# A change to a kernel

A Trainium2 kernel in raw Bass. Each change is traced through the code before it is run; then its result is given, and at the end why.

## The inputs

From the reference program:

~~~python
kernel_name = 'mk_gnn_resnorm_d1_gnn_r32_4e9b6c'
_drawn_inputs = setup_inputs
def setup_inputs(seed: int=0):
    np.random.seed(seed)
    _w = jnp.asarray
    def _rec_inputs():
        import jax
        import jax.numpy as jnp
        _gk = jax.random.key(seed)
        x = -0.000202 + 1 * jax.random.normal(jax.random.fold_in(_gk, 1), (3125, 128), jnp.float32)
        _s = jax.random.randint(jax.random.fold_in(_gk, 2), (25000,), 0, 3125, jnp.int32)
        _d = jax.random.randint(jax.random.fold_in(_gk, 3), (25000,), 0, 3125, jnp.int32)
        _loop = jnp.arange(3125, dtype=jnp.int32)
        src = jnp.concatenate([_s, _d, _loop])
        dst = jnp.concatenate([_d, _s, _loop])
        _o = jnp.argsort(dst, stable=True)
        src = src[_o]
        dst = dst[_o]
        edge_attr_128 = -8.513e-05 + 0.999844 * jax.random.normal(jax.random.fold_in(_gk, 12), (53125, 128), jnp.float32)
        return (x, src, dst, edge_attr_128)
    x, src, dst, edge_attr_128 = _rec_inputs()
    def _L0_gnn_setup():
        import jax, jax.numpy as jnp
        import numpy as np
        N_NODES = 50000
        N_EDGES = 20000
        EMB = 128
        BN_EPS = 1e-05
        key = jax.random.key(seed)
        ks = jax.random.split(key, 8)
        node_feat = jax.random.normal(ks[0], (N_NODES, EMB), dtype=jnp.float32)
        edge_feat = jax.random.normal(ks[1], (N_EDGES, EMB), dtype=jnp.float32)
        src = jax.random.randint(ks[2], (N_EDGES,), 0, N_NODES, dtype=jnp.int64)
        dst = jax.random.randint(ks[3], (N_EDGES,), 0, N_NODES, dtype=jnp.int64)
        eps = jnp.zeros((1,), dtype=jnp.float32)
        W1 = jax.random.normal(ks[4], (EMB, 2 * EMB), dtype=jnp.float32) * (1.0 / np.sqrt(EMB))
        b1 = jnp.zeros((2 * EMB,), dtype=jnp.float32)
        gamma = jnp.ones((2 * EMB,), dtype=jnp.float32)
        beta = jnp.zeros((2 * EMB,), dtype=jnp.float32)
        W2 = jax.random.normal(ks[5], (2 * EMB, EMB), dtype=jnp.float32) * (1.0 / np.sqrt(2 * EMB))
        b2 = jnp.zeros((EMB,), dtype=jnp.float32)
        return {'node_feat': node_feat, 'edge_feat': edge_feat, 'src': src, 'dst': dst, 'eps': eps, 'W1': W1, 'b1': b1, 'gamma': gamma, 'beta': beta, 'W2': W2, 'b2': b2}
    _L0_gnn_all = _L0_gnn_setup()
    _L0_gnn_in = {k: v for k, v in _L0_gnn_all.items() if k in ('eps', 'W1', 'b1', 'gamma', 'beta', 'W2', 'b2')}
    del _L0_gnn_all
    return {'x': x, 'src': src, 'dst': dst, 'edge_attr_128': edge_attr_128, 'L0_gnn_eps': _L0_gnn_in['eps'], 'L0_gnn_W1': _L0_gnn_in['W1'], 'L0_gnn_b1': _L0_gnn_in['b1'], 'L0_gnn_gamma': _L0_gnn_in['gamma'], 'L0_gnn_beta': _L0_gnn_in['beta'], 'L0_gnn_W2': _L0_gnn_in['W2'], 'L0_gnn_b2': _L0_gnn_in['b2']}
def setup_inputs(seed=0):
    import zlib
    import numpy as np
    out = dict(_drawn_inputs(seed))
    spreads = {'L0_gnn_b1': (0.0, 0.1),
     'L0_gnn_gamma': (1.0, 0.2),
     'L0_gnn_beta': (0.0, 0.1),
     'L0_gnn_b2': (0.0, 0.1)}
    factors = {}
    for name, (base, spread) in spreads.items():
        noise = np.random.default_rng([zlib.crc32(name.encode()), seed]).standard_normal(out[name].shape)
        drawn = base * np.exp(spread * noise) if base else spread * noise
        out[name] = jnp.asarray(drawn.astype(out[name].dtype))
    for name, factor in factors.items():
        out[name] = (out[name] * factor).astype(out[name].dtype)
    return out
~~~

## The kernel

This version passes the check below. Parts that the changes do not touch are left out, as marked.

~~~python
import itertools
from contextlib import ExitStack
import numpy as np
import concourse.bass as bass
from concourse import mybir
ALU = mybir.AluOpType
ACT = mybir.ActivationFunctionType
AX_X = mybir.AxisListType.X
F32 = mybir.dt.float32
F16 = mybir.dt.float16
BF16 = mybir.dt.bfloat16
I32 = mybir.dt.int32
P = 128
BANK = 512
LN_EPS = 1e-5
BN_EPS = 1e-5
ROWS = 2
GROUP = P * ROWS
WIN = 20
WIN_A = 12
FROM_B = 5
WIN_B = 15
GROUPS_C = 158
BLOCKS_C = (12, 12, 17, 25, 30, 30, 22, 10)
CHUNK = 2
CHUNKS = 4
SLOTS = 7
BATCH = 4
BATCHES = 3
CARRY = 8
RING_K = 8
AHEAD = 4
BANKS_C = 3
ACC = 3
SUMS = 5
BANKS_S = 3
LAG = 2
SETTLE = 2
MARGIN = 30
SPARE = 72
LOADS = 16
PAD = 8192
PARTS = 3
FIRST = 17
SLOTS_W = (2, 6, 10, 14, 18)
SUMMED = (0, 1, 2, 3)
SPLITS_W = (19, 22, 26)
RESTS_W = (8, 11, 14, 17)
ROWS_W = (4, 7, 10, 13, 16, 20)
COLUMNS_W = (4, 22, 26, 50, 56, 62)
SCALES_W = (7, 31, 35, 58, 64, 70)
STAGES_G = (16, 48, 96)
STAGES_W = (6, 33, 54)
W_LISTS = 4
W_CLAMP = 2
W_TESTS = 72
PORT = 14
BATCHES_G = 2
KEEP = 0
KEEP_FROM = 0
ROUNDS = 16
SUM = 670
COUNT = 750
KEPT = 0
HITS = 2280
HITS_W = 16
GAP = 6
GATHER_FIRST = 20000
ACT_FROM = 5
FILL_HEAD = 14
FILLS = ((6, 2), (9, 1))
LOAD_0 = 16
def lay_out(inputs):
    x, src, dst, edge = (np.asarray(inputs[name]) for name in ("x", "src", "dst", "edge_attr_128"))
    n, d = x.shape
    e = src.shape[0]
    nt, g = -(-n // P), -(-e // GROUP)
    def listed(v):
        return np.pad(v, (0, g * GROUP - e), mode="edge").reshape(g, ROWS, P).transpose(2, 0, 1).reshape(P, g * ROWS)
    def spread(v):
        return np.broadcast_to(v, (P, v.shape[0]))
    heads = np.concatenate([listed(dst)[:, :ROWS * FIRST], listed(src)[:, :ROWS * FIRST], spread(dst[::GROUP][:FIRST])], axis=1)
    rows = np.pad(x, ((0, nt * P - n), (0, 0))).reshape(nt, P, d).transpose(1, 0, 2).reshape(P, nt * d)
    edges = np.pad(edge, ((0, g * GROUP - e), (0, 0))).reshape(g, ROWS, P, d).transpose(2, 0, 1, 3).reshape(P, g * ROWS * d)
    laid = {"x": x, "x_columns": x.T, "x_rows": rows, "src_lists": listed(src), "dst_lists": listed(dst),
            "dst_firsts": dst[::GROUP], "head_lists": heads, "edge_lists": edges}
    for name in ("L0_gnn_eps", "L0_gnn_W1", "L0_gnn_b1", "L0_gnn_gamma", "L0_gnn_beta", "L0_gnn_W2", "L0_gnn_b2"):
        laid[name] = np.asarray(inputs[name])
    return {name: np.ascontiguousarray(v) for name, v in laid.items()}
def gnn_layer(nc, E, x, xt, xp, src, dst, starts, heads, edge, eps, w1, b1, gamma, beta, w2, b2, out):
    N, D = x.shape
    H = w1.shape[1]
    HH = H // P
    NT = -(-N // P)
    NL = N - (NT - 1) * P
    NB = -(-N // BANK)
    G = -(-E // GROUP)
    GL = E - (G - 1) * GROUP
    T = G * ROWS
    GC = GROUPS_C
    NG = G - GC
    F = len(BLOCKS_C)
    ENDS = [sum(BLOCKS_C[:f + 1]) for f in range(F)]
    def nominal(g):
        return g * GROUP * N // E
    STARTS = [0] + [2 * ((nominal(g) - MARGIN) // 2) for g in ENDS[:-1]]
    CNT = 2 * -(-(nominal(GC - 1) + 1 + MARGIN + WIN) // 2)
    SIZES = [hi - lo for lo, hi in zip(STARTS, STARTS[1:] + [CNT])]
    KEYS_A = NT * WIN_A
    KEYS_B = NT * WIN_B
    KEYS_E = KEYS_B + KEYS_B % 2
    KEYS = NT * WIN
    UNITS = NT * PARTS
    def spans(c_at):
        return [c_at[g - 1] + SETTLE for g in ENDS[:-1]] + [G]
    def share(ready, w):
        for f in range(F - 1):
            if ready[f] <= w < ready[f + 1]:
                n, i = ready[f + 1] - ready[f], w - ready[f]
                return f, UNITS * i // n, UNITS * (i + 1) // n
        return 0, 0, 0
    def arrange():
        order = [(w + 1) * NG // G > w * NG // G for w in range(G)]
        total = 0
        for _ in range(ROUNDS):
            ready = spans([w for w in range(G) if not order[w]])
            step = (total - GATHER_FIRST) / (NG - 1)
            old, now, m, n, order = order, 0, 0, 0, []
            for w in range(G):
                if total:
                    gathered = n < NG - 1 and (m == GC or now >= GATHER_FIRST + n * step) or w == G - 1
                else:
                    gathered = old[w]
                f, u0, u1 = share(ready, w)
                own = SUM if gathered else SUM + COUNT + KEPT * (KEEP_FROM <= m < KEEP)
                now += max(own, HITS * (w < HITS_W)) + (u1 - u0) * (SIZES[f] + GAP)
                order.append(gathered)
                m, n = m + (not gathered), n + gathered
            total = now
        return order
    IN_WINDOW = arrange()
    C_AT = [w for w in range(G) if not IN_WINDOW[w]]
    G_AT = [w for w in range(G) if IN_WINDOW[w]]
    C_OF = {w: m for m, w in enumerate(C_AT)}
    G_OF = {w: n for n, w in enumerate(G_AT)}
    READY = spans(C_AT)
    def units(w):
        return share(READY, w)
    ROW_PIECES = [(t, t + 4) for t in range(0, NT - 5, 4)] + [(NT - 5, NT - 3), (NT - 3, NT - 1), (NT - 1, NT)]
    EARLY = STARTS[-1] // BANK
    KB = -(-GC // CARRY)
    assert D == P and H == HH * P and 0 < GL and GC % 2 == 0 and ENDS[-1] == GC and BANK == 4 * P
    assert KEYS <= BANK and max(SIZES) <= BANK and C_AT[0] == 0 and G_AT[-1] == G - 1 and GC % CHUNK == 0
    assert NG > SLOTS and 4 * (NB - 1) + 1 == NT
    def width(b):
        return min(BANK, N - b * BANK)
    def rows_of(t):
        return NL if t == NT - 1 else P
    out_v = out.rearrange("p (t d) -> p t d", d=D)
    with ExitStack() as ctx:
        def sb(name, shape, dt=F32):
            return ctx.enter_context(nc.sbuf_tensor(name, shape, dt))
        def sem(name):
            return ctx.enter_context(nc.semaphore(name))
        big = sb("big", [P, NT * CNT // 2])
        at = [0]
        def part(n):
            v = big[:, at[0]:at[0] + n]
            at[0] += n
            assert at[0] <= NT * CNT // 2
            return v
        cnt = big[:, :].bitcast(F16).rearrange("p (t n) -> p t n", t=NT)
        hT = part(HH * N).rearrange("p (h n) -> p h n", h=HH)
        oN = part(NT * D).rearrange("p (t d) -> p t d", d=D)
        hit_all = part(NB * BANK).rearrange("p (b n) -> p b n", b=NB)
        msg = part(ROWS * D).rearrange("p (j d) -> p j d", d=D)
        grow = part(ROWS * D).rearrange("p (j d) -> p j d", d=D)
        iota_n = part(BANK)
        zeros = part(P)
        dcol = part(T)
        rl = part(2 * BANK).rearrange("p (a n) -> p a n", a=2)
        bst = part(HH * NB * 6).rearrange("p (h b s) -> p h b s", h=HH, b=NB)
        lst = part(NT * 6).rearrange("p (t s) -> p t s", s=6)
        lag = part(NT * 2).rearrange("p (t s) -> p t s", s=2)
        lsd, lrs, lnb = (part(NT) for _ in range(3))
        bag = part(HH * 2).rearrange("p (h s) -> p h s", s=2)
        sd, rsd, scl, ms, sft = (part(HH) for _ in range(5))
        def corner(i, n):
            end = ((NT - i) * CNT - SPARE) // 2
            return big[:, end - n:end]
        LAP = E // N
        LAPS = -(-G // LAP)
        assert E == N * LAP and GROUP % LAP * (LAP - 1) < LAP
        dst_l = corner(0, T).bitcast(I32)
        src_l = corner(1, GC * ROWS).bitcast(I32)
        hi = corner(2, GC * ROWS).bitcast(I32)
        starts_l = corner(3, G).bitcast(I32)
        heads_l = corner(11, (2 * ROWS + 1) * FIRST).bitcast(I32)
        dst_h, src_h = (heads_l[:, i * ROWS * FIRST:(i + 1) * ROWS * FIRST] for i in range(2))
        starts_h = heads_l[:, 2 * ROWS * FIRST:]
        same = corner(4, GC)
        gap = corner(5, G - 1)
        past = corner(6, GC)
        least_first, most_first = (corner(i, LAPS * LAP)[0:1, :].bitcast(I32) for i in (7, 8))
        strays = corner(9, G)[0:1, :]
        minus = corner(10, P // 2).bitcast(BF16)
        CORNER = next(m for m in range(GC) if nominal(m) + MARGIN + WIN > CNT - SPARE - 2 * (T + 1))
        xN = sb("xN", [P, NT, D])
        xr = sb("xr", [P, NT, D])
        x3_room = sb("x3_room", [P, NT * D // 2])
        x3 = x3_room[:, :].bitcast(BF16).rearrange("p (t d) -> p t d", d=D)
        aggT = sb("aggT", [P, N + WIN])
        w1_sb = sb("w1_sb", [P, H])
        w2_sb = sb("w2_sb", [P, HH, D])
        col = sb("col", [P, 3, HH])
        ones = sb("ones", [P, P])
        ident = sb("ident", [P, P])
        iota_w = sb("iota_w", [P, ROWS, WIN_B])
        iota_k = sb("iota_k", [P, KEYS_A], F16)
        iota_b = sb("iota_b", [P, KEYS_E], F16)
        iota_c = sb("iota_c", [P, CARRY, NT], F16)
        pads = sb("pads", [P, ROWS])
        b2_l = sb("b2_l", [P, D])
        eps_1 = sb("eps_1", [P, 2])
# ... lines 225 to 229 left out
        TESTS = 10
# ... lines 231 to 239 left out
        ebuf = sb("ebuf", [P, CHUNKS, CHUNK, ROWS * D])
        egat = sb("egat", [P, SLOTS, ROWS * D])
        hit_c = sb("hit_c", [P, BATCHES, BATCH * ROWS, WIN_B])
        hit_g = sb("hit_g", [P, BATCHES_G, BATCH * ROWS, WIN_B])
        hit_k = sb("hit_k", [P, RING_K, KEYS_A + KEYS_E], F16)
        hit_l = sb("hit_l", [P, RING_K, ROWS, P], F16)
        hit_n = sb("hit_n", [P, 2, CARRY, NT], F16)
        tick = sb("tick", [P, 2])
        epsc = sb("epsc", [P, 2])
        warm = sb("warm", [1, 1])
        ps = ctx.enter_context(nc.psum_tensor("ps", [P, 8, BANK], F32))
        def sum_of(w):
            at = w % 2 * BANK // 2
            return ps[:, SUMS + w // 2 % BANKS_S, at:at + WIN]
# ... lines 254 to 339 left out
        rows_written = sem("rows_written")
        slot_gathered = [sem(f"slot_gathered{k}") for k in range(SLOTS)]
        chunk_loaded = [sem(f"chunk_loaded{a}") for a in range(CHUNKS)]
        slot_loaded = [sem(f"slot_loaded{k}") for k in range(SLOTS)]
        def upper(v):
            return v.bitcast(BF16).rearrange("p t (d two) -> p t d two", two=2)[:, :, :, 1]
        block = ctx.enter_context(nc.Block())
        edge_g = edge.rearrange("p (g c) -> p g c", c=ROWS * D)
        def pieces(b):
            return 4 * b, min(4 * b + 4, NT)
        def columns_of(g):
            return max(0, nominal(g) - MARGIN) // BANK, min(N - 1, nominal(g) + MARGIN + WIN) // BANK
        early_g = columns_of(GC)[0]
        T_ORDER = [0] + [b for i in range(NB) for b in (early_g + i, 1 + i) if (b < NB if b >= early_g else b == 1 + i)]
        T_ORDER = list(dict.fromkeys(T_ORDER))
        X_AT = list(ROWS_W)
        T_AT = list(COLUMNS_W)
        SCALE_AT = list(SCALES_W)
        SLOT_AT = list(SLOTS_W)
        CHUNK_AT = [CHUNK * c - (5 if c < 12 else 6 if c == 12 else 7) for c in range(3, GC // CHUNK)]
        W_WEIGHTS = 40
        assert len(SLOT_AT) == SLOTS - 2 and len(set(CHUNK_AT)) == len(CHUNK_AT)
        SUM_B = list(SUMMED)
        SPLIT_B = [b for b in range(NB) if b not in SUM_B]
        SPLIT_AT = list(SPLITS_W)
        REST_AT = list(RESTS_W)
        LAST_AT = [w + 2 for w in REST_AT]
        def store_of(w):
            return next(m for m in range(GC) if C_AT[m] >= w)
        assert len(SPLIT_AT) == len(SPLIT_B) and len(REST_AT) == len(SUM_B) and G % 2 == 0 and LAG == 2 and len(T_AT) == len(SCALE_AT) == len(X_AT) == NB - 1 and CHUNKS == 4
        STAGES = list(STAGES_G) + [GC]
        def stage_of(g):
            return next(k for k, end in enumerate(STAGES) if g < end)
        assert all(width(b) == BANK for b in SUM_B) and LAST_AT[-1] < READY[1]
        def load_from(g):
            return 0 if g < LOAD_0 else max(LOAD_0, g - g % LOADS)
        def load_to(g):
            return LOAD_0 if g < LOAD_0 else min(g - g % LOADS + LOADS, GC)
        assert G_AT[0] > 1 and W_CLAMP < min(G_AT[0], C_AT[LOADS]) + LAG
        def light(w):
            return w in G_OF or C_OF[w] % BATCH == BATCH - 1
        def lights(w, n):
            return list(itertools.islice((v for v in range(w, G) if light(v)), n))
        PLACES_AT, CARRY_AT, KEYS_AT = zip(*(lights(w, 3) for w in STAGES_W))
        TEST_AT = lights(W_TESTS, 15)[::2]
        ADD_AT = [next(w for w in range(READY[f] + 1, G) if light(w)) for f in range(1, F - 1)] + [G + 1]
        W_LAST = W_TESTS - 2
        assert FIRST == STAGES[0] + 1 and STAGES[0] == LOADS == LOAD_0
        assert W_LISTS + 1 < G_AT[0]
        TEST_F = next(f for f in range(1, F) if READY[f] + 8 > TEST_AT[-1])
        W_WORST = READY[TEST_F] + 8
        W_SHARED = W_WORST + 4
        assert TEST_AT[-1] < W_WORST and W_SHARED + 2 < READY[TEST_F + 1]
        assert TEST_AT[-1] + LAG < C_AT[CORNER] and W_LISTS < PLACES_AT[0] and KEYS_AT[-1] < W_TESTS
        @block.sync
        def _(sp):
            sp.dma_start(heads_l, heads).then_inc(heads_loaded, 16)
            def rows_piece(b):
                t0, t1 = pieces(b)
                sp.dma_start(xN[:, t0:t1, :], xp[:, t0 * D:t1 * D].rearrange("p (t d) -> p t d", d=D)).then_inc(x_loaded[b], 16)
            def columns_piece(b):
                v = slice(b * BANK, b * BANK + width(b))
                sp.dma_start(aggT[:, v], xt[:, v]).then_inc(columns_loaded[b], 16)
            def chunk(c):
                sp.dma_start(ebuf[:, c % CHUNKS, :, :],
                             edge_g[:, c * CHUNK:(c + 1) * CHUNK, :]).then_inc(chunk_loaded[c % CHUNKS], 16)
            def slot(n):
                sp.dma_start(egat[:, n % SLOTS, :], edge_g[:, GC + n, :]).then_inc(slot_loaded[n % SLOTS], 16)
            chunk(0)
            slot(0)
# ... lines 410 to 418 left out
            for w in range(G):
# ... lines 420 to 428 left out
                if w in G_OF:
                    if G_OF[w] + SLOTS < NG:
                        sp.wait_ge(window_summed, w + 1)
                        slot(G_OF[w] + SLOTS)
                elif C_OF[w] in CHUNK_AT:
                    sp.wait_ge(window_summed, w + 1)
# ... lines 435 to 445 left out
                def group(g):
                    sp.dma_start(ebuf[:, 0, 0, :], edge_g[:, g, :]).then_inc(gen_edges_loaded, 16)
# ... lines 448 to 469 left out
        def _(pool):
# ... lines 471 to 486 left out
            def gather(to, ix, op=ALU.bypass):
                pool.sem_inc(gather_released, 1)
                return nc.gpsimd.indirect_dma_start(to, None, x[:, :], bass.IndirectOffsetOnAxis(ap=ix, axis=0),
                                                    compute_op=op)
            pool.wait_ge(sources_loaded, 16)
            for n in range(NG):
                k = n % SLOTS
                pool.wait_ge(slot_loaded[k], 16 * (n // SLOTS) + 16)
                for j in range(ROWS):
                    m = n * ROWS + j
# ... lines 497 to 526 left out
            def scale_x(b, scaled):
                v = aggT[:, b * BANK:b * BANK + width(b)]
                nc.scalar.activation(v, v, ACT.Copy, scale=eps_1[:, 1:2]).then_inc(scaled, 1)
            def store(made, stored):
                for n in range(NB * HH):
                    b, h = n // HH, n % HH
                    act.wait_ge(made, n + 1)
                    nc.scalar.activation(hT[:, h, b * BANK:b * BANK + width(b)], ps[:, n % BANKS_C, 0:width(b)],
                                         ACT.Identity, bias=col[:, 0, h:h + 1]).then_inc(stored, 1)
# ... lines 536 to 588 left out
            def deviation(a):
                t0, t1 = ROW_PIECES[a]
                r = rows_of(t1 - 1)
                act.wait_ge(row_moments_made, t1)
                nc.scalar.activation(lsd[0:r, t0:t1], lag[0:r, t0:t1, 1], ACT.Sqrt,
                                     bias=epsc[0:r, 1:2]).then_inc(row_deviations_made, 1)
            def normalise(a):
                t0, t1 = ROW_PIECES[a]
                r = rows_of(t1 - 1)
                act.wait_ge(row_shifts_made, a + 1)
                for t in range(t0, t1):
                    k = (t - t0) * D
                    nc.scalar.activation(oN[0:r, t, :], ps[0:r, (a + 4) % 8, k:k + D], ACT.Identity,
                                         scale=lrs[0:r, t:t + 1], bias=lnb[0:r, t:t + 1]).then_inc(rows_normalised, 1)
# ... lines 603 to 609 left out
        def _(pe):
            def fill(bank, n, v=iota_b[:, :]):
                for _ in range(n):
                    nc.tensor.matmul(ps[:, bank, 0:KEYS_B], v[:, 0:P], v[:, 0:KEYS_B], start=True, stop=True,
                                     skip_group_check=True)
            pe.wait_ge(head_filler_made, 1)
            fill(0, FILL_HEAD, hit_k[:, RING_K - 1, :])
            pe.wait_ge(iotas_made, 3)
            def sum_rest(i):
                b = SUM_B[i]
                t0, t1 = pieces(b)
                pe.wait_ge(x_loaded[b], 16)
                if i == 0:
                    pe.wait_ge(minus_made, 1)
                if i > 0:
                    pe.wait_ge(x_last_stored, i)
                nc.tensor.matmul(ps[:, ACC + 1, :], ident[:, :], xN[:, t0:t1, :].rearrange("p t d -> p (t d)"),
                                 start=True, stop=False, skip_group_check=True)
                nc.tensor.matmul(ps[:, ACC + 1, :].rearrange("p (t d) -> p t d", d=D), minus, upper(xN[:, t0:t1, :]),
                                 start=False, stop=False, skip_group_check=True).then_inc(x_rest_summed, 1)
            def sum_last(i):
                t0, t1 = pieces(SUM_B[i])
                pe.wait_ge(x_rest_stored, i + 1)
                nc.tensor.matmul(ps[:, ACC + 1, :].rearrange("p (t d) -> p t d", d=D), minus, upper(xr[:, t0:t1, :]),
                                 start=False, stop=True, skip_group_check=True).then_inc(x_last_summed, 1)
            def hidden(n0, n1, complete, made, stored):
                for n in range(n0, n1):
                    b, h = n // HH, n % HH
                    pe.wait_ge(complete, b + 1)
                    if n >= BANKS_C:
                        pe.wait_ge(stored, n - BANKS_C + 1)
                    nc.tensor.matmul(ps[:, n % BANKS_C, 0:width(b)], w1_sb[:, h * P:(h + 1) * P],
                                     aggT[:, b * BANK:b * BANK + width(b)], start=True,
                                     stop=True).then_inc(made, 1)
# ... lines 644 to 664 left out
            def edge_sum(w, j, rows_v, hits_v):
                c0, n = (0, WIN_A) if j == 0 else (FROM_B, WIN_B)
                last = nc.tensor.matmul(sum_of(w)[:, c0:c0 + n], rows_v[:, j * D:(j + 1) * D], hits_v[:, 0:n],
                                        start=(w % 2 == 0 and j == 0), stop=(j == ROWS - 1),
                                        skip_group_check=True)
                if j == ROWS - 1:
                    last.then_inc(window_summed, 1)
            def counted(m):
                return ps[:, m % BANKS_C, 0:KEYS].rearrange("p (t n) -> p t n", n=WIN)
            def counts_a(m):
# ... lines 675 to 678 left out
                if m > 0:
                    if (m - 1) % CARRY == 0:
                        pe.wait_ge(carry_hits_made, (m - 1) // CARRY + 1)
                    nc.tensor.matmul(counted(m)[:, :, 0], hit_l[:, (m - 1) % RING_K, 1, :],
                                     hit_n[:, (m - 1) // CARRY % 2, (m - 1) % CARRY, :], start=True, stop=False,
                                     skip_group_check=True)
                nc.tensor.matmul(counted(m)[:, :, 0:WIN_A], hit_l[:, m % RING_K, 0, :],
                                 hit_k[:, m % RING_K, 0:KEYS_A].rearrange("p (t n) -> p t n", n=WIN_A),
                                 start=(m == 0), stop=False, skip_group_check=True)
            def counts_b(m):
                nc.tensor.matmul(counted(m)[:, :, FROM_B:WIN], hit_l[:, m % RING_K, 1, :],
                                 hit_k[:, m % RING_K, KEYS_A:KEYS_A + KEYS_B].rearrange("p (t n) -> p t n", n=WIN_B),
                                 start=False, stop=True, skip_group_check=True).then_inc(counts_made, 1)
            for w in range(G):
# ... lines 693 to 697 left out
                if w in G_OF:
                    n = G_OF[w]
                    k = n % SLOTS
                    if n % BATCH == 0:
                        pe.wait_ge(slot_hits_made, n // BATCH + 1)
                    pe.wait_ge(slot_gathered[k], 32 * (n // SLOTS) + 32)
                    rows_v = egat[:, k, :]
                    hits = hit_g[:, n // BATCH % BATCHES_G, :, :]
# ... lines 706 to 739 left out
            def preload(a0, a1):
                for a in range(a0, a1):
                    t0, t1 = ROW_PIECES[a]
                    r = rows_of(t1 - 1)
                    nc.tensor.matmul(ps[0:r, (a + 4) % 8, 0:(t1 - t0) * D], ident[0:r, 0:r],
                                     xN[0:r, t0:t1, :].rearrange("p t d -> p (t d)"), start=True, stop=False,
                                     skip_group_check=True)
            def products():
                for a, (t0, t1) in enumerate(ROW_PIECES):
                    b = t0 // 4
                    pe.wait_ge(relu_half0_made, b + 1 + max(0, b + 1 - ACT_FROM))
                    pe.wait_ge(relu_half1_made, min(b + 1, ACT_FROM))
                    for t in range(t0, t1):
                        r = rows_of(t)
                        k = (t - t0) * P
                        for h in range(HH):
                            last = nc.tensor.matmul(ps[0:r, (a + 4) % 8, k:k + D], hT[:, h, t * P:t * P + r], w2_sb[:, h, :],
                                                    start=False, stop=(h == HH - 1), skip_group_check=True)
                    last.then_inc(rows_made, 1)
# ... lines 759 to 792 left out
        def _(dve):
            nc.vector.memset(hit_k[:, RING_K - 1, :], 1.0).then_inc(head_filler_made, 1)
            nc.vector.memset(epsc[:, 0:1], BN_EPS).then_inc(bounds_made, 1)
            nc.vector.memset(epsc[:, 1:2], LN_EPS).then_inc(bounds_made, 1)
            nc.vector.memset(aggT[:, N:N + WIN], 0.0).then_inc(bounds_made, 1)
            nc.vector.memset(over[:, :], -1.0).then_inc(bounds_made, 1)
            for k, v in enumerate((WIN_A - 1, WIN - 1, WIN, -1, 0, 0, FROM_B)):
                nc.vector.memset(limit[:, k:k + 1], float(v)).then_inc(bounds_made, 1)
            dst_g = dst_l.rearrange("p (g t) -> p g t", t=ROWS)
            src_g = src_l.rearrange("p (g t) -> p g t", t=ROWS)
            rel_g = rel[:, :].rearrange("p (g t) -> p g t", t=ROWS)
            hi_g = hi.rearrange("p (g t) -> p g t", t=ROWS)
            dst_hg = dst_h.rearrange("p (g t) -> p g t", t=ROWS)
            src_hg = src_h.rearrange("p (g t) -> p g t", t=ROWS)
            key_g = key[:, :, :].rearrange("p (g t) two -> p g t two", t=ROWS)
            lo_g = lo[:, :, :].rearrange("p (g t) two -> p g t two", t=ROWS)
            def nearness(g0, g1, made=rel_made):
                n = g1 - g0
                ends, firsts_p = (dst_g, starts_l) if g0 else (dst_hg, starts_h)
                nc.vector.tensor_tensor(rel_g[:, g0:g1, :], ends[:, g0:g1, :],
                                        firsts_p[:, g0:g1].unsqueeze(2).to_broadcast([P, n, ROWS]),
                                        ALU.subtract).then_inc(made, 1)
            def stage_places(k):
                g0, g1 = ([0] + STAGES)[k:k + 2]
                nearness(g0, g1)
                nc.vector.tensor_scalar(hi_g[:, g0:g1, :], (src_g if g0 else src_hg)[:, g0:g1, :], 7, None,
                                        ALU.arith_shift_right).then_inc(places_made, 1)
            def stage_keys(k):
                g0, g1 = ([0] + STAGES)[k:k + 2]
                n = g1 - g0
                dve.wait_ge(places_made, k + 1)
                dve.wait_ge(rel_made, k + 1)
                for t, span in ((0, WIN_A), (1, WIN_B)):
                    nc.vector.scalar_tensor_tensor(out=key_g[:, g0:g1, t, :], in0=hi_g[:, g0:g1, t].unsqueeze(2).to_broadcast([P, n, 2]),
                                                   scalar=float(span), in1=rel_g[:, g0:g1, t].unsqueeze(2).to_broadcast([P, n, 2]),
                                                   op0=ALU.mult, op1=ALU.add).then_inc(key_made, 1)
                nc.vector.scalar_tensor_tensor(out=lo[:, ROWS * g0:ROWS * g1, :],
                                               in0=hi[:, ROWS * g0:ROWS * g1].unsqueeze(2).to_broadcast([P, ROWS * n, 2]),
                                               scalar=float(-P),
                                               in1=(src_l if g0 else src_h)[:, ROWS * g0:ROWS * g1].unsqueeze(2).to_broadcast([P, ROWS * n, 2]),
                                               op0=ALU.mult, op1=ALU.add).then_inc(lo_made, 1)
            def stage_carry(k):
                g0, g1 = ([0] + STAGES)[k:k + 2]
                dve.wait_ge(places_made, k + 1)
                ends, firsts_p = (dst_g, starts_l) if g0 else (dst_hg, starts_h)
                nc.vector.tensor_tensor(same[:, g0:g1], ends[:, g0:g1, 1], firsts_p[:, g0 + 1:g1 + 1],
                                        ALU.is_equal).then_inc(same_made, 1)
                dve.wait_ge(same_made, k + 1)
                nc.vector.scalar_tensor_tensor(out=carry[:, g0:g1], in0=hi_g[:, g0:g1, 1], scalar=1.0, in1=same[:, g0:g1],
                                               op0=ALU.add, op1=ALU.mult).then_inc(carry_made, 1)
            def clamp(v, g0, g1, done):
                low = firsts[:, g0:g1]
                nc.vector.tensor_tensor(low, v, least_first[:, g0:g1], ALU.max).then_inc(lows_made, 1)
                dve.wait_ge(lows_made, done + 1)
                nc.vector.tensor_tensor(low, low, most_first[:, g0:g1], ALU.min).then_inc(lows_made, 1)
            rel_s = rel[:, :].rearrange("p (g t) -> p t g", t=ROWS)
            def find(k, v, op):
                nc.vector.tensor_reduce(found[:, k:k + 1], v, AX_X, op).then_inc(tests_made, 1)
            def find_first_rows():
                dve.wait_ge(rel_made, len(STAGES))
                dve.wait_ge(rel_gathered_made, 1)
                find(0, rel_s[:, 0, :], ALU.max)
                find(5, rel_s[:, 0, :], ALU.min)
            def find_second_rows():
                find(1, rel_s[:, 1, :], ALU.max)
                find(6, rel_s[:, 1, :], ALU.min)
            def find_gaps():
                nc.vector.tensor_tensor(gap, starts_l[:, 1:G], starts_l[:, 0:G - 1], ALU.subtract).then_inc(tests_made, 1)
                dve.wait_ge(tests_made, 5)
                find(2, gap, ALU.max)
            def find_past(t, done):
                dve.wait_ge(tests_made, done)
                nc.vector.tensor_tensor(past, rel_s[:, t, 0:GC], gap[:, 0:GC], ALU.subtract).then_inc(tests_made, 1)
                dve.wait_ge(tests_made, done + 1)
                find(3 + t, past, ALU.max)
            def find_strays():
                dve.wait_ge(lows_made, 4)
                nc.vector.tensor_tensor(strays, starts_l[0:1, :], firsts[:, :], ALU.not_equal).then_inc(tests_made, 1)
                dve.wait_ge(bounds_made, 11)
                dve.wait_ge(tests_made, 11)
                nc.vector.tensor_reduce(over[0:1, 7:8], strays, AX_X, ALU.max).then_inc(tests_made, 1)
                nc.vector.tensor_copy(over[0:1, 8:9], starts_l[0:1, 0:1]).then_inc(tests_made, 1)
            def find_worst():
                nc.vector.tensor_tensor(over[:, 0:5], found[:, 0:5], limit[:, 0:5], ALU.subtract).then_inc(tests_made, 1)
                nc.vector.tensor_tensor(over[:, 5:7], limit[:, 5:7], found[:, 5:7], ALU.subtract).then_inc(tests_made, 1)
                dve.wait_ge(tests_made, 15)
                nc.vector.tensor_reduce(over[:, TESTS:TESTS + 1], over[:, 0:TESTS], AX_X, ALU.max).then_inc(worst_found, 1)
                dve.wait_ge(worst_found, 1)
                nc.vector.tensor_scalar(over[:, TESTS + 1:TESTS + 2], over[:, TESTS:TESTS + 1], 0.5, None,
                                        ALU.is_gt).then_inc(worst_found, 1)
            def hits(r, n, to):
                near = r.rearrange("p (g t) -> p g t", t=ROWS).unsqueeze(3).to_broadcast([P, n, ROWS, WIN_B])
                return nc.vector.tensor_tensor(to[:, 0:n * ROWS, :].rearrange("p (g t) c -> p g t c", t=ROWS),
                                               iota_w[:, :, :].unsqueeze(1).to_broadcast([P, n, ROWS, WIN_B]), near, ALU.is_equal)
            def hits_c(b):
                if b >= BATCHES:
                    dve.wait_ge(window_summed, C_AT[BATCH * (b - BATCHES + 1) - 1] + 1)
                n = min(BATCH, GC - b * BATCH)
                dve.wait_ge(rel_made, stage_of(b * BATCH + n - 1) + 1)
                hits(rel[:, ROWS * b * BATCH:ROWS * (b * BATCH + n)], n, hit_c[:, b % BATCHES, :, :]).then_inc(chunk_hits_made, 1)
            def hits_g(b):
                if b >= BATCHES_G:
                    dve.wait_ge(window_summed, G_AT[BATCH * (b - BATCHES_G + 1) - 1] + 1)
                g = GC + b * BATCH
                n = min(BATCH, G - 1 - g)
                if n:
                    last = hits(rel[:, ROWS * g:ROWS * (g + n)], n, hit_g[:, b % BATCHES_G, :, :])
                if g + BATCH >= G:
                    dve.wait_ge(last_made, 2)
                    last = hits(rel_last[:, :], 1, hit_g[:, b % BATCHES_G, n * ROWS:, :])
                last.then_inc(slot_hits_made, 1)
            def hits_k(m):
                r = m % RING_K
                if m == RING_K - 2:
                    dve.wait_ge(window_summed, 1)
                if m >= RING_K:
                    dve.wait_ge(counts_made, m - RING_K + 3)
                if m in [0] + STAGES[:-1]:
                    dve.wait_ge(key_made, 2 * stage_of(m) + 2)
                    dve.wait_ge(lo_made, stage_of(m) + 1)
                def pairs(v):
                    return v.rearrange("p (n two) -> p n two", two=2)
                keys = key[:, 2 * m:2 * m + 4, :].rearrange("p (g j) two -> p g j two", j=ROWS)
                nc.vector.tensor_tensor(hit_k[:, r:r + 2, 0:KEYS_A].rearrange("p g (n two) -> p g n two", two=2),
                                        pairs(iota_k[:, 0:KEYS_A]).unsqueeze(1).to_broadcast([P, 2, KEYS_A // 2, 2]),
                                        keys[:, :, 0, :].unsqueeze(2).to_broadcast([P, 2, KEYS_A // 2, 2]),
                                        ALU.is_equal).then_inc(first_keys_made, 1)
                if m < PORT:
                    dve.wait_ge(first_keys_made, m // 2 + 1)
                nc.vector.tensor_tensor(hit_k[:, r:r + 2, KEYS_A:KEYS_A + KEYS_E].rearrange("p g (n two) -> p g n two", two=2),
                                        pairs(iota_b[:, :]).unsqueeze(1).to_broadcast([P, 2, KEYS_E // 2, 2]),
                                        keys[:, :, 1, :].unsqueeze(2).to_broadcast([P, 2, KEYS_E // 2, 2]),
                                        ALU.is_equal)
                nc.vector.tensor_tensor(hit_l[:, r:r + 2, :, :].rearrange("p g j (n two) -> p (g j) n two", two=2),
                                        pairs(iota_k[:, 0:P]).unsqueeze(1).to_broadcast([P, 2 * ROWS, P // 2, 2]),
                                        lo[:, 2 * m:2 * m + 4, :].unsqueeze(2).to_broadcast([P, 2 * ROWS, P // 2, 2]),
                                        ALU.is_equal).then_inc(key_hits_made, 2)
            def hits_n(b):
                if b >= 2:
                    dve.wait_ge(counts_made, CARRY * (b - 1) + 1)
                n = min(CARRY, GC - b * CARRY)
                dve.wait_ge(carry_made, stage_of(b * CARRY + n - 1) + 1)
                k = carry[:, b * CARRY:b * CARRY + n]
                nc.vector.tensor_tensor(hit_n[:, b % 2, 0:n, :], iota_c[:, 0:n, :],
                                        k.unsqueeze(2).to_broadcast([P, n, NT]), ALU.is_equal
                                        ).then_inc(carry_hits_made, 1)
            def rest(b):
                t0, t1 = pieces(b)
                dve.wait_ge(x_loaded[b], 16)
                nc.vector.tensor_tensor(xr[:, t0:t1, :], xN[:, t0:t1, :], upper(xN[:, t0:t1, :]),
                                        ALU.subtract).then_inc(x_rest_made, 1)
            def part_3(b):
                t0, t1 = pieces(b)
                v = xr[:, t0:t1, :]
                dve.wait_ge(x_rest_made, SPLIT_B.index(b) + 1)
                nc.vector.tensor_tensor(x3[:, t0:t1, :], v, upper(v), ALU.subtract).then_inc(x_last_made, 1)
            def add_block(f, done):
                dve.wait_ge(block_multiplied, f + 1)
                dve.wait_ge(window_added, done)
                v = aggT[:, STARTS[f]:STARTS[f] + SIZES[f]]
                nc.vector.tensor_tensor(v, v, ps[:, ACC + f % 2, 0:SIZES[f]], ALU.add).then_inc(block_added, 1)
            dve.wait_ge(constants_made, 2)
            nc.vector.tensor_scalar(ident[:, :], ident[:, :], 0.0, None, ALU.is_equal).then_inc(ident_made, 1)
            dve.wait_ge(ident_made, 1)
            nc.vector.tensor_scalar(minus, ident[:, :], -1.0, None, ALU.mult).then_inc(minus_made, 1)
            dve.wait_ge(heads_loaded, 16)
            stage_places(0)
            dve.wait_ge(bands_made, 2)
            dve.wait_ge(iotas_made, 4)
            hits_c(0)
            stage_keys(0)
            hits_k(0)
            clamp(starts_h[0:1, 0:LOADS], 0, LOADS, 0)
            stage_carry(0)
            hits_n(0)
            hits_k(2)
            for w in range(G + LAG):
                for v in (w - LAG - 1, w - LAG) if w > LAG and (w - LAG) % 2 == 1 else ():
                    if v in C_OF:
                        g = C_OF[v]
                        n = g - load_from(g)
                        if n == 0:
                            dve.wait_ge(lows_made, 2 if g < LOADS else 4)
                            regs_c = [dve.alloc_register(f"first_c{g}_{i}") for i in range(load_to(g) - g)]
                            dve.load(regs_c, firsts[0:1, g:g + len(regs_c)])
                            lows_c = [nc.snap(r, donate=True, min_val=0, max_val=N - 1) for r in regs_c]
                        first = lows_c[n]
                    else:
                        g = GC + G_OF[v]
                        n = g % LOADS
                        if n == 0 or G_OF[v] == 0:
                            dve.wait_ge(lows_made, 4)
                            regs_g = [dve.alloc_register(f"first_g{g}_{i}") for i in range(LOADS)]
                            dve.load(regs_g, firsts[0:1, g - n:g - n + LOADS])
                            lows_g = [nc.snap(r, donate=True, min_val=0, max_val=N - 1) for r in regs_g]
                        first = lows_g[n]
                    b0, b1 = columns_of(g)
                    if v < 4 * NB or b0 != b1:
                        dve.wait_ge(x_scaled, max(T_ORDER.index(b) for b in range(b0, b1 + 1)) + 1)
                    if v % 2 == 0:
                        dve.wait_ge(window_summed, v + 2)
                    if v > 0:
                        dve.wait_ge(window_added, v)
                    to = aggT[:, bass.ds(first, WIN)]
                    nc.vector.tensor_tensor(to, to, sum_of(v), ALU.add).then_inc(window_added, 1)
                if w in C_OF:
                    m = C_OF[w]
                    if m % 2 == 0 and m + AHEAD < GC:
                        hits_k(m + AHEAD)
                    if m % BATCH == 1 and m + BATCH - 1 < GC:
                        hits_c(m // BATCH + 1)
                    if m % CARRY == 2 and m // CARRY + 1 < KB:
                        hits_n(m // CARRY + 1)
                elif w in G_OF and G_OF[w] % BATCH == 1 and G_OF[w] + BATCH - 1 < NG:
                    hits_g(G_OF[w] // BATCH + 1)
                if w in PLACES_AT:
                    stage_places(PLACES_AT.index(w) + 1)
                if w in CARRY_AT:
                    stage_carry(CARRY_AT.index(w) + 1)
                if w in KEYS_AT:
                    stage_keys(KEYS_AT.index(w) + 1)
                if w == W_LISTS:
                    dve.wait_ge(lists_loaded, 48)
                    nearness(GC, G, rel_gathered_made)
                if w == W_LISTS + 1:
                    dve.wait_ge(rel_gathered_made, 1)
                    hits_g(0)
                if w == W_CLAMP:
                    dve.wait_ge(firsts_loaded, 16)
                    clamp(firsts[:, LOADS:G], LOADS, G, 2)
                if w in SPLIT_AT:
                    rest(SPLIT_B[SPLIT_AT.index(w)])
                if w - 1 in SPLIT_AT:
                    part_3(SPLIT_B[SPLIT_AT.index(w - 1)])
                if w == W_LAST:
                    dve.wait_ge(constants_made, 1)
                    nc.vector.tensor_scalar(pads[:, :], pads[:, :], float(GL), float(-PAD), ALU.is_ge,
                                            ALU.mult).then_inc(last_made, 1)
                    dve.wait_ge(last_made, 1)
                    nc.vector.tensor_tensor(rel_last[:, :], rel[:, T - ROWS:T], pads[:, :], ALU.add).then_inc(last_made, 1)
                if w == TEST_AT[0]:
                    find_first_rows()
                if w == TEST_AT[1]:
                    find_second_rows()
                if w == TEST_AT[2]:
                    find_gaps()
                if w == TEST_AT[3]:
                    find_past(0, 6)
                if w == TEST_AT[4]:
                    find_past(1, 8)
                if w == TEST_AT[5]:
                    find_strays()
                if w == TEST_AT[6]:
                    find_worst()
                if w == TEST_AT[7]:
                    nc.vector.memset(cnt[:, :, CNT - SPARE:CNT], 0.0).then_inc(spare_zeroed, 1)
                if w == W_SHARED:
                    dve.wait_ge(worst_shared, 1)
                    nc.vector.tensor_scalar(wide[:, :], ps[:, ACC + (TEST_F + 1) % 2, 0:1], 0.5, None,
                                            ALU.is_gt).then_inc(wide_made, 1)
                    dve.wait_ge(wide_made, 1)
                    nc.vector.memset(tick[:, 0:1], 0.0).then_inc(path_known, 1)
                if w in ADD_AT:
                    add_block(ADD_AT.index(w), (w - LAG + 1) // 2 * 2)
                    if w == ADD_AT[F - 2]:
                        dve.wait_ge(block_added, F - 1)
                        nc.vector.memset(tick[:, 1:2], 0.0).then_inc(sums_complete, EARLY)
            def hidden_stats(stored):
                for n in range(NB * HH):
                    b, h = n // HH, n % HH
                    dve.wait_ge(stored, n + 1)
                    nc.vector.bn_stats(bst[:, h, b, :],
                                       hT[:, h, b * BANK:b * BANK + width(b)]).then_inc(hidden_stats_made, 1)
            def last_sums():
                add_block(F - 1, G)
                dve.wait_ge(block_added, F)
                nc.vector.memset(tick[:, 0:1], 0.0).then_inc(sums_complete, NB - EARLY)
            dve.wait_ge(path_known, 1)
            flag = dve.value_load(wide[0:1, 0:1], min_val=0, max_val=1)
            with dve.If(flag == 0):
                last_sums()
                hidden_stats(hidden_stored)
            with dve.Else():
                last_sums()
                dve.wait_ge(gen_lists_loaded, 32)
                nc.vector.memset(zeros, 0.0).then_inc(gen_zeros_made, 1)
                nc.vector.tensor_copy(dcol, dst_again).then_inc(gen_columns_made, 1)
                dve.wait_ge(gen_columns_made, 1)
                nc.vector.tensor_tensor(dcol[:, T - ROWS:T], dcol[:, T - ROWS:T], pads[:, :],
                                        ALU.add).then_inc(gen_columns_made, 1)
                dve.wait_ge(gen_columns_made, 2)
                dve.wait_ge(gen_iota_made, 1)
                dve.wait_ge(gen_x_scaled, NB)
                with dve.Fori(0, G) as g:
                    dve.wait_ge(gen_edges_loaded, g * 16 + 16)
                    dve.wait_ge(gen_rows_gathered, g * 32 + 32)
                    for j in range(ROWS):
                        dve.wait_ge(gen_products_made, g * ROWS + (j + 1))
                        nc.vector.tensor_tensor(msg[:, j, :], ebuf[:, 0, 0, j * D:(j + 1) * D], grow[:, j, :],
                                                ALU.add).then_inc(gen_messages_made, 1)
                        for b in range(NB):
                            last = nc.vector.tensor_scalar(hit_all[:, b, :], iota_n, float(b * BANK),
                                                           dcol[:, bass.ds(g * ROWS + j, 1)], ALU.add, ALU.is_equal)
                        dve.wait_ge(gen_messages_made, g * ROWS + (j + 1))
                        last.then_inc(gen_hits_made, 1)
                dve.wait_ge(gen_products_made, G * ROWS + 2)
                for b in range(NB):
                    v = aggT[:, b * BANK:b * BANK + width(b)]
                    nc.vector.tensor_tensor(v, v, ps[:, b, 0:width(b)], ALU.add).then_inc(gen_sums_complete, 1)
                hidden_stats(gen_hidden_stored)
            dve.wait_ge(hidden_stats_made, NB * HH)
            for h in range(HH):
                nc.vector.bn_aggr(bag[:, h, :],
                                  bst[:, h, :, :].rearrange("p b s -> p (b s)")).then_inc(hidden_moments_made, 1)
            dve.wait_ge(deviation_made, 1)
            nc.vector.reciprocal(rsd[:, :], sd[:, :]).then_inc(scale_steps, 1)
            dve.wait_ge(scale_steps, 1)
            nc.vector.tensor_tensor(scl[:, :], rsd[:, :], col[:, 1, :], ALU.mult).then_inc(scale_steps, 1)
            dve.wait_ge(scale_steps, 2)
            nc.vector.tensor_tensor(ms[:, :], bag[:, :, 0], scl[:, :], ALU.mult).then_inc(scale_steps, 1)
            dve.wait_ge(scale_steps, 3)
            nc.vector.tensor_tensor(sft[:, :], col[:, 2, :], ms[:, :], ALU.subtract).then_inc(scale_steps, 1)
            dve.wait_ge(scale_steps, 4)
            for b in range(ACT_FROM):
                r = rl[:, b % 2, 0:width(b)]
                hb = hT[:, 1, b * BANK:b * BANK + width(b)]
                if b >= 2:
                    dve.wait_ge(relu_half1_made, b - 1)
                nc.vector.tensor_scalar(r, hb, scl[:, 1:2], sft[:, 1:2], ALU.mult, ALU.add).then_inc(half1_scaled, 1)
                dve.wait_ge(half1_scaled, b + 1)
                nc.vector.tensor_scalar(hb, r, 0.0, None, ALU.max).then_inc(relu_half1_made, 1)
            def stats(a):
                t0, t1 = ROW_PIECES[a]
                r = rows_of(t1 - 1)
                dve.wait_ge(rows_made, a + 1)
                for t in range(t0, t1):
                    k = (t - t0) * D
                    nc.vector.bn_stats(lst[0:r, t, :], ps[0:r, (a + 4) % 8, k:k + D]).then_inc(row_stats_made, 1)
            def moments(a):
                t0, t1 = ROW_PIECES[a]
                r = rows_of(t1 - 1)
                for t in range(t0, t1):
                    dve.wait_ge(row_stats_made, t + 1)
                    nc.vector.bn_aggr(lag[0:r, t, :], lst[0:r, t, :]).then_inc(row_moments_made, 1)
            def shifts(a):
                t0, t1 = ROW_PIECES[a]
                r = rows_of(t1 - 1)
                dve.wait_ge(row_deviations_made, a + 1)
                nc.vector.reciprocal(lrs[0:r, t0:t1], lsd[0:r, t0:t1]).then_inc(row_inverses_made, 1)
                dve.wait_ge(row_inverses_made, a + 1)
                nc.vector.scalar_tensor_tensor(out=lnb[0:r, t0:t1], in0=lag[0:r, t0:t1, 0], scalar=-1.0,
                                               in1=lrs[0:r, t0:t1], op0=ALU.mult,
                                               op1=ALU.mult).then_inc(row_shifts_made, 1)
# ... lines 1146 to 1157 left out
def kernel(**inputs):
# ... lines 1159 to 1164 left out
    for name, a in lay_out(inputs).items():
        arrays[f"in_{name}_dram"] = a
        args.append(nc.dram_tensor(f"in_{name}_dram", a.shape, _mybir.dt.from_np(a.dtype), kind="ExternalInput").ap())
    n, d = inputs["x"].shape
    nt = -(-n // P)
    out = nc.dram_tensor("out_0_dram", (P, nt * d), _mybir.dt.float32, kind="ExternalOutput").ap()
# ... lines 1171 to 1175 left out
~~~

## The check

Each version is built for the chip and then run in the instruction-level simulator with its race detector on. The run must end, and the outputs must be finite and agree with the reference within bounds. A version can fail by a data race, a semaphore race, a deadlock, NaN or inf, wrong values, a read of memory that it has not written, or a refusal by the build. The simulator fills memory that was never written with NaN and refuses most reads of bytes that still belong to an earlier tile. The race detector takes semaphore waits and drains, with what follows from them, as order. Queue order serves between TensorE's matmuls and transposes, except in the row-tile case below; on another engine it does not order a compute instruction's write after an earlier compute instruction's read, whatever the distance. It also counts as data races, when nothing orders them, two engines on one PSUM bank and 32-partition quadrant, reads included; two matmuls from different row tiles of one tiling mode into one bank and quadrant; and two Pool instructions in which different Q7 cores both read or both write the same 16 partitions, the cores being counted from each operand's start partition. A wait on an engine's compute instruction covers its earlier compute instructions. Most reads of SBUF or PSUM bytes last written under another tensor's name are refused, padding included.

## Change 1, to the kernel above

~~~diff
--- before.py
+++ after.py
@@ -24,12 +24,12 @@
 BLOCKS_C = (12, 12, 17, 25, 30, 30, 22, 10)
 CHUNK = 2
 CHUNKS = 4
-SLOTS = 7
+SLOTS = 5
 BATCH = 4
 BATCHES = 3
 CARRY = 8
-RING_K = 8
-AHEAD = 4
+RING_K = 10
+AHEAD = 6
 BANKS_C = 3
 ACC = 3
 SUMS = 5
@@ -42,7 +42,7 @@
 PAD = 8192
 PARTS = 3
 FIRST = 17
-SLOTS_W = (2, 6, 10, 14, 18)
+SLOTS_W = (2, 6, 10)
 SUMMED = (0, 1, 2, 3)
 SPLITS_W = (19, 22, 26)
 RESTS_W = (8, 11, 14, 17)
~~~

### Trace

1. The diff, in order.
 - `SLOTS` 7 to 5: `egat`, `slot_gathered`, `slot_loaded`, the moduli of slot and gather, and `len(SLOT_AT) == SLOTS - 2`.
 - `RING_K` 8 to 10: `hit_k`, `hit_l`, their moduli, the filler slot `RING_K - 1`, and the waits in `hits_k`.
 - `AHEAD` 4 to 6: the argument of `hits_k(m + AHEAD)`.
 - `SLOTS_W` to (2, 6, 10): `SLOT_AT`.

2. SLOTS. Does the assert hold? `len(SLOT_AT)` is 3 and 5 - 2 = 3. NG = 208 - 158 = 50, so `NG > SLOTS` holds. In the loop, `slot(G_OF[w] + SLOTS)` issues group n + 5 into slot n % 5 after `window_summed` reaches w + 1, so the sum that reads slot n is over first. For n = 0 that is slot(5) into slot 0, and the last is slot(49) at n = 44. `slot_loaded[k]` is awaited at 16 * (n // 5) + 16, and `slot_gathered[k]` at 32 * (n // 5) + 32, in agreement. Slots 1 to 4 are issued in part by omitted lines, which are not guessed at. Nothing wrong shows here.

3. Space. KEYS_A = 300 and KEYS_E = 376, so one `hit_k` slot is 676 * 2 = 1352 bytes and one `hit_l` slot is 512. Growth is 2 * 1864 = 3728 bytes, less 2 * 1024 for `egat`, a net 1680. The visible tensors add up as follows: `big` 25 * 2416 / 2 * 4 = 120800; `xN`, `xr` and `x3_room` 32000; `aggT` 12580; the weights and small constants to `eps_1` about 5500; `ebuf` 8192, `egat` 5120, `hit_c` 1440, `hit_g` 960, `hit_k` 13520, `hit_l` 5120, `hit_n` 800. That is about 206050 bytes of the about 208 KiB that the Trainium skill's SBUF page gives as usable. About 6.9 KB is left for the omitted declarations (`rel`, `key`, `lo`, `firsts`, `carry` and others). `rel` at 1664, two arrays near 1264, and about 1700 for the rest fit, though the full total cannot be formed.

4. Ring reuse. RING_K = 10 is even, so r and r + 1 never wrap out of range. `hits_k(10)` overwrites slots 0 and 1 and waits `counts_made >= 10 - 10 + 3 = 3`, that is counts 0, 1 and 2, which covers the use of `hit_l[:, (m - 1) % RING_K, 1, :]` by m = 2. `hits_k(8)` meets `m == RING_K - 2` and waits `window_summed >= 1`, past the filler that reads slot 9. The ring arithmetic is sound.

5. AHEAD. Which even m are made? The prologue issues `hits_k(0)` and `hits_k(2)`. The loop issues `hits_k(m + AHEAD)` for even m, so C index 0 gives `hits_k(6)`, index 2 gives 8, index 150 gives 156. With 4 the first would have been `hits_k(4)`. Now no printed line issues `hits_k(4)`, so ring slots 4 and 5 get no first write.

6. What meets this first, a read of slot 4 or a wait? Inside `hits_k`, each call increments `first_keys_made` by 1, then `if m < PORT: dve.wait_ge(first_keys_made, m // 2 + 1)` with PORT = 14. Call 0: value 1, wait 1. Call 2: value 2, wait 2. Call 6, third in order: value 3, wait 6 // 2 + 1 = 4. The fourth increment can come only from the next `hits_k`, later on the same queue behind this wait. VectorE therefore stops at w = 0, within its own instruction stream.

7. Could the PE read slot 4 before that shows? `key_hits_made` gets `2` only at the end of a call, so it stays at 4 from calls 0 and 2. The wait in `counts_a` is in omitted lines. Independently, VectorE never issues `hits_c(1)` (C index 1) or any window addition, so `chunk_hits_made` stays at 1 and `window_added` at 0, and later windows starve. Windows 0 to 3 are summed and a few counts run on slots 0 to 3, then PE has nothing to proceed with. ScalarE and the tail wait on VectorE in turn.

8. Had the wait at 6 been passable, slot 4 would be read unwritten and `key_hits_made` would end at 156 instead of 158. Both lie behind the earlier stop.

9. Weighing: the stop at `dve.wait_ge(first_keys_made, 4)` with a count of 3 is certain on every schedule from the printed lines, and comes first. A refusal for space is a lesser possibility. The forecast is a hang.

Verdict before the run: it deadlocks (chance of passing: 2 in 100).

### Result

The version deadlocked.

~~~text
DeadlockException: Deadlock detected!
simulate(): machine quiescent with 14 timeline(s) still parked — deadlock:
  Core 0: DVE waits for an instruction of its own.
  The program has branches, so an instruction said to be still to come may never run.
  Core 0: DVE is stuck at I-4940 (TensorTensor, kernel.py:922): first_keys_made (Sem136) is 3 and must be >= 4. DVE I-4945 (TensorTensor, kernel.py:916) would add 1, but comes 3 instructions after this wait, on the same engine; 74 more instructions would add to it.
  Core 0: SP is stuck at I-71 (DMACopy, kernel.
~~~

## Trying a fix

Steps 5 and 6 found it: DVE's third call, `hits_k(6)`, needs `first_keys_made` 4 but has 3, so `hits_k(4)` must join the prologue. Likewise, `AHEAD` 6 calls `hits_k(16)` at w = 11, before `KEYS_AT[0]` = 12 makes its keys; those move to w = 9.

~~~diff
--- before.py
+++ after.py
@@ -381,5 +381,5 @@
         def lights(w, n):
             return list(itertools.islice((v for v in range(w, G) if light(v)), n))
-        PLACES_AT, CARRY_AT, KEYS_AT = zip(*(lights(w, 3) for w in STAGES_W))
+        PLACES_AT, CARRY_AT, KEYS_AT = zip(*((v[0], v[1], v[1]) for v in (lights(w, 2) for w in STAGES_W)))
         TEST_AT = lights(W_TESTS, 15)[::2]
         ADD_AT = [next(w for w in range(READY[f] + 1, G) if light(w)) for f in range(1, F - 1)] + [G + 1]
@@ -967,4 +967,5 @@
             hits_n(0)
             hits_k(2)
+            hits_k(4)
             for w in range(G + LAG):
                 for v in (w - LAG - 1, w - LAG) if w > LAG and (w - LAG) % 2 == 1 else ():
~~~

The third call now waits for 3, the fourth for 4, and all 79 pairs are made. Windows 9 and 13 are gathered first, so `stage_keys(1)` at w = 9 precedes `hits_k(16)` at C index 10, w = 11. Its places are made at w = 7. The ring wait stays at C index minus 1, as before the change. The run reached the simulator, so space fits. What remains is a left-out line tied to `SLOTS` or `AHEAD`. Chance of passing: 85 in 100.

The patched version passed the check.

The run confirms that `hits_k(4)` and the earlier `stage_keys` together suffice; it was not run on a chip. The patch cures the fault and keeps all of the change. No run tested the `KEYS_AT` hunk alone, so its need rests on the recount. It gives up the window of its own that `stage_keys` had after `stage_carry`, in all three stages. A prologue loop over `range(0, AHEAD, 2)` could supply the missing call instead.

## Why change 1 failed

Two rules decide the case, both from the code: the `first_keys_made` wait, whose threshold comes from the index m, holds only if each even m before it had its call, and a stage's keys must be issued ahead of the first `hits_k` that waits for them. Before the change, `AHEAD` 4 started the loop at `hits_k(4)` and put `hits_k(16)` at C index 12, after `KEYS_AT[0]`. On a chip VectorE would hang too: the Trainium skill's PSUM page calls that queue strict FIFO.

The trace in hindsight. The trace's forecast was right. Step 6 decided it, by the right cause, which the message confirmed.

Step 5 is false in "ring slots 4 and 5 get no first write": `hits_k(14)` would write them, 14 % 10 = 4, were it reached; only the data for m = 4 and 5 is never made.

Step 4 looked at the `counts_made` and `window_summed` waits but left out `key_made`, so the second stop at `hits_k(16)` went unseen; by the recount the patched version does not have it. Step 7's account of what PE still completes rested on left-out lines. The result settles step 3's doubt about space: the version was built. Step 8's end count of 156 is false, because it leaves out the second stop: only seven calls come before `hits_k(16)`, so `key_hits_made` could reach 14 at most.

To carry over. When a lookahead constant changes, list every call the prologue and loop then make, and recount each wait that derives its threshold from the call's index. Also check that each stage the earlier calls wait for is still issued ahead of them, where it is made on the same queue.
